# A change to a kernel

A Trainium2 kernel in Tile for eight cores. Each change is traced through the code before it is run; then its result is given, and at the end why.

## The inputs

From the reference program:

~~~python
kernel_name = 'mk_adaln_d1_jaxref_r8_a389e4'
~~~

The reference program's inputs, by name, type and shape, before any split over the cores:

~~~text
L0_attn_x: bfloat16 [16, 512, 128]
L0_attn_wq: bfloat16 [128, 128]
L0_attn_bq: bfloat16 [128]
L0_attn_wk: bfloat16 [128, 128]
L0_attn_bk: bfloat16 [128]
L0_attn_wv: bfloat16 [128, 128]
L0_attn_bv: bfloat16 [128]
L0_attn_wo: bfloat16 [128, 128]
L0_attn_bo: bfloat16 [128]
L0_ffn_gate_w: bfloat16 [8, 128]
L0_ffn_w1: bfloat16 [8, 128, 128]
L0_ffn_w2: bfloat16 [8, 128, 128]
L0_ffn_w3: bfloat16 [8, 128, 128]
L0_ffn_w1s: bfloat16 [1, 128, 128]
L0_ffn_w2s: bfloat16 [1, 128, 128]
L0_ffn_w3s: bfloat16 [1, 128, 128]
L0_c: bfloat16 [16, 128]
L0_wmod: bfloat16 [128, 768]
~~~

## The kernel

This version passes the check below.

~~~python
from contextlib import ExitStack
from concourse import bass_isa, mybir
import concourse.bass as bass
import concourse.tile as tile
from concourse.libnrt import ArmIdentity
from concourse.replica_groups import get_dma_mask_from_physical
F32 = mybir.dt.float32
BF16 = mybir.dt.bfloat16
ACTF = mybir.ActivationFunctionType
ALU = mybir.AluOpType
AX = mybir.AxisListType
ET = mybir.EngineType
PSUM = bass.MemoryType.PSUM
NB = 2
S = 512
D = 128
H = 16
NW = 8
PAD = 32
NE = 8
BIG = -1.0e30
L_HI, L_LO = 1.0e28, 1.0e-30
SHIFT = 40.0
EPS = 1e-5
SCALE = 8 ** -0.5
NC = 8
ARMS = 256
def _chip(k):
    a = ArmIdentity(k, n=ARMS)
    return [m for m in range(ARMS) if m // 128 == k // 128 and ArmIdentity(m, n=ARMS).pa.rid == a.pa.rid]
_ROUTES = {}
def _route(k, rank):
    if (k, rank) not in _ROUTES:
        src = ArmIdentity(k, n=ARMS).pa
        to = next(a.pa for a in (ArmIdentity(m, n=ARMS) for m in _chip(k)) if a.logical % NC == rank)
        _ROUTES[k, rank] = to, (get_dma_mask_from_physical(src.phys, to.phys) if src.phys != to.phys else 0)
    return _ROUTES[k, rank]
def input_shard_spec():
    c8 = ("core_a", "core_b", "hbm")
    return {"L0_attn_x": (c8, None, None), "L0_c": (c8, None)}
def kernel(tc, ins, outs):
    with ExitStack() as ctx:
        _body(ctx, tc, tc.nc, ins, outs[0])
def _body(ctx, tc, nc, ins, out):
    ent = ctx.enter_context
    cst = ent(tc.tile_pool(name="cst", bufs=1))
    wk = ent(tc.tile_pool(name="wk", bufs=2))
    sp = ent(tc.tile_pool(name="sp", bufs=2, space=PSUM))
    mp = ent(tc.tile_pool(name="mp", bufs=2, space=PSUM))
    pp = ent(tc.tile_pool(name="pp", bufs=2, space=PSUM))
    V, A, T, G = nc.vector, nc.scalar, nc.tensor, nc.gpsimd
    def ct(name, shape, dt=BF16):
        return cst.tile(shape, dt, name=name)
    x = ins["L0_attn_x"]
    xl0 = ct("xl0", [128, 4, D])
    xt = [ct(f"xt{b}", [128, 4, D]) for b in range(NB)]
    cc_ = ct("cc", [128, 2])
    cols = ct("cols", [128, 4])
    gwT = ct("gwT", [128, 8])
    wmod = ct("wmod", [128, 768])
    wsq = ct("wsq", [128, 4, 128])
    w1 = ct("w1", [128, NE + 1, 128])
    w2 = ct("w2", [128, NE + 1, 128])
    w3 = ct("w3", [128, NE + 1, 128])
    ident = ct("ident", [128, 128])
    sel = ct("sel", [128, 64])
    amask = ct("amask", [128, 3, 128])
    bmask = ct("bmask", [128, 8, 64])
    hmask = ct("hmask", [128, 8], F32)
    hmaskw = ct("hmaskw", [128, 8, 64])
    ones1 = ct("ones1", [1, 128])
    onesq = ct("onesq", [128, 128])
    zer = ct("zer", [128, 512])
    epst = ct("epst", [128, 1], F32)
    colf = ct("colf", [128, 4], F32)
    mod = ct("mod", [128, 6, 2], F32)
    gsc = ct("gsc", [128, 2, 2], F32)
    wT = ct("wT", [128, 4, 128])
    sc = ct("sc", [128, 2], F32)
    schi = ct("schi", [128, 2])
    sclo = ct("sclo", [128, 2])
    woG = [ct(f"woG{b}", [128, 128]) for b in range(NB)]
    w2G = [ct(f"w2G{b}", [128, NE + 1, 128]) for b in range(NB)]
    gbr = ct("gbr", [128, 2, 128])
    brow = [ct(f"brow{b}", [1, 128]) for b in range(NB)]
    hT = [ct(f"hT{b}", [128, S + 2 * PAD]) for b in range(NB)]
    kT = [ct(f"kT{b}", [128, S + 2 * PAD]) for b in range(NB)]
    q = [ct(f"q{b}", [128, S]) for b in range(NB)]
    qx = [ct(f"qx{b}", [128, NW, 8, 64]) for b in range(NB)]
    vt = [ct(f"vt{b}", [128, NW, 8, 18]) for b in range(NB)]
    onz = [ct(f"onz{i}", [128, 2, 8, 16]) for i in range(2)]
    rla = ct("rla", [128, NB, NW, 8], F32)
    oT = [ct(f"oT{b}", [128, S]) for b in range(NB)]
    y = [ct(f"y{b}", [128, 4, 128], F32) for b in range(NB)]
    h2T = [ct(f"h2T{b}", [128, 4, 128]) for b in range(NB)]
    gg = [ct(f"gg{b}", [128, 4, 2, 128]) for b in range(NB)]
    gT = [ct(f"gT{b}", [128, 2, 512]) for b in range(NB)]
    gbs = [ct(f"gbs{b}", [128, NE + 1, 512]) for b in range(NB)]
    xg = [ct(f"xg{b}", [128, NE + 1, 512]) for b in range(NB)]
    ob = [ct(f"ob{b}", [128, 4, 128]) for b in range(NB)]
    xh = {k: ct(f"xh{k}", [128, 4, 128]) for k in ("a0", "a1", "m0", "m1")}
    st = {k: ct(f"st{k}", [128, 4, 6], F32) for k in xh}
    mv = {k: ct(f"mv{k}", [128, 4, 2], F32) for k in xh}
    rs = {k: ct(f"rs{k}", [128, 4], F32) for k in xh}
    nm = {k: ct(f"nm{k}", [128, 4], F32) for k in xh}
    def dma(o, i):
        nc.sync.dma_start(out=o, in_=i)
    def loads():
        xa = x[0].rearrange("(j p) d -> p j d", p=128)
        dma(xl0[:, 0:2], xa[:, 0:2])
        dma(cc_[:], ins["L0_c"].rearrange("b d -> d b"))
        dma(wmod[:, 0:256], ins["L0_wmod"][:, 0:256])
        dma(xl0[:, 2:4], xa[:, 2:4])
        dma(wsq[:, 0, :], ins["L0_attn_wq"][:, :])
        dma(wsq[:, 1, :], ins["L0_attn_wk"][:, :])
        dma(cols[:, 0:1], ins["L0_attn_bq"].rearrange("(d o) -> d o", o=1))
        dma(cols[:, 1:2], ins["L0_attn_bk"].rearrange("(d o) -> d o", o=1))
        dma(wsq[:, 2, :], ins["L0_attn_wv"][:, :])
        dma(xt[1][:], x[1].rearrange("(p j) d -> p j d", j=4))
        dma(wmod[:, 256:768], ins["L0_wmod"][:, 256:768])
        dma(wsq[:, 3, :], ins["L0_attn_wo"][:, :])
        dma(cols[:, 2:3], ins["L0_attn_bv"].rearrange("(d o) -> d o", o=1))
        dma(cols[:, 3:4], ins["L0_attn_bo"].rearrange("(d o) -> d o", o=1))
        dma(xt[0][:], x[0].rearrange("(p j) d -> p j d", j=4))
        dma(gwT[:], ins["L0_ffn_gate_w"].rearrange("e d -> d e"))
        for t, n in ((w1, "w1"), (w3, "w3"), (w2, "w2")):
            dma(t[:, 0, :], ins["L0_ffn_" + n + "s"][0])
            dma(t[:, 1:9, :], ins["L0_ffn_" + n].rearrange("e d h -> d e h"))
    def consts1():
        V.memset(zer[:], 0.0)
        V.memset(epst[:], EPS)
        G.memset(ident[:], 0.0)
        G.affine_select(out=ident[:], in_=ident[:], pattern=[[-1, 128]], compare_op=ALU.not_equal,
                        fill=1.0, base=0, channel_multiplier=1)
        V.memset(ones1[:], 1.0)
        V.memset(onesq[:], 1.0)
        V.memset(amask[:, 1, :], SHIFT / SCALE / -BIG)
        V.tensor_tensor(sel[:], ident[:, 0:64], ident[:, 64:128], ALU.add)
        V.tensor_scalar(bmask[:], sel[:].unsqueeze(1).to_broadcast([128, 8, 64]), BIG, None, ALU.mult)
        for hb in (0, 64):
            am = amask[hb:hb + 64, 1, :]
            G.affine_select(out=am, in_=am, pattern=[[1, 128]], compare_op=ALU.is_ge,
                            fill=1.0, base=0, channel_multiplier=-1)
            G.affine_select(out=am, in_=am, pattern=[[-1, 128]], compare_op=ALU.is_ge,
                            fill=1.0, base=64, channel_multiplier=1)
        for t in (hT[0], kT[0]):
            G.memset(t[:, 0:PAD], 0.0)
            G.memset(t[:, PAD + S:], 0.0)
        G.tensor_copy(amask[:, 0, :], amask[:, 1, :])
        G.memset(amask[:, 0, 0:32], 1.0)
        G.tensor_copy(amask[:, 2, :], amask[:, 1, :])
        G.memset(amask[:, 2, 96:128], 1.0)
        for b in range(NB):
            G.memset(vt[b][:, :, :, 16:17], 1.0)
            V.memset(gg[b][:], 0.0)
        for t in onz:
            G.memset(t[:], 0.0)
        for t in (hT[1], kT[1]):
            G.memset(t[:, 0:PAD], 0.0)
            G.memset(t[:, PAD + S:], 0.0)
    def consts2():
        V.tensor_reduce(hmask[:], sel[:].rearrange("p (j d) -> p j d", d=8), AX.X, ALU.add)
        V.tensor_copy(hmaskw[:], hmask[:].unsqueeze(2).to_broadcast([128, 8, 64]))
    def bn(k, src, js):
        for j in js:
            V.bn_stats(st[k][:, j, :], src[:, j, :])
    def aggr(k, js):
        for j in js:
            V.bn_aggr(mv[k][:, j, :], st[k][:, j, :])
    def rstd(k, js):
        sl = slice(js[0], js[-1] + 1)
        A.activation(rs[k][:, sl], mv[k][:, sl, 1], ACTF.Ln, bias=epst[:])
        A.activation(rs[k][:, sl], rs[k][:, sl], ACTF.Exp, scale=-0.5)
    nwt = {}
    def newton(k):
        if k not in nwt:
            nwt[k] = [ct(f"{n}{k}", [128, 4], F32) for n in ("nu", "num", "ny", "nt")]
        u, um, yy, t = nwt[k]
        I32 = mybir.dt.int32
        out = [
            lambda: V.tensor_scalar(u[:], mv[k][:, :, 1], EPS, None, ALU.add),
            lambda: V.tensor_scalar(um[:], u[:], -0.5, None, ALU.mult),
            lambda: V.tensor_scalar(t[:].bitcast(I32), u[:].bitcast(I32), 1, None, ALU.logical_shift_right),
            lambda: V.tensor_scalar(yy[:].bitcast(I32), t[:].bitcast(I32), -1, 0x5f3759df, ALU.mult, ALU.add),
        ]
        for i in range(3):
            dst = rs[k] if i == 2 else yy
            out += [
                lambda: V.tensor_tensor(t[:], yy[:], yy[:], ALU.mult),
                lambda: V.tensor_tensor(t[:], t[:], um[:], ALU.mult),
                lambda dst=dst: V.scalar_tensor_tensor(dst[:], t[:], 1.5, yy[:], ALU.add, ALU.mult),
            ]
        return out
    def norm_v(k, src, js):
        for j in js:
            V.tensor_scalar(xh[k][:, j, :], src[:, j, :], mv[k][:, j, 0:1], rs[k][:, j:j + 1],
                            ALU.subtract, ALU.mult)
    def norm_g(k, src, js):
        sl = slice(js[0], js[-1] + 1)
        G.tensor_tensor(nm[k][:, sl], mv[k][:, sl, 0], rs[k][:, sl], ALU.mult)
        G.tensor_scalar(nm[k][:, sl], nm[k][:, sl], -1.0, None, ALU.mult)
        for j in js:
            G.tensor_scalar(xh[k][:, j, :], src[:, j, :], rs[k][:, j:j + 1], nm[k][:, j:j + 1],
                            ALU.mult, ALU.add)
    def xposes(k, js):
        ps = mp.tile([128, 4, 128], BF16, name="xhT", tag="m")
        for j in js:
            T.transpose(ps[:, j, :], xh[k][:, j, :], ident[:])
        return ps
    def silu_c1():
        A.activation(sc[:], cc_[:], ACTF.Exp, scale=-1.0)
        V.tensor_scalar(sc[:], sc[:], 1.0, None, ALU.add)
    def silu_c2():
        V.reciprocal(sc[:], sc[:])
    def silu_c3():
        V.tensor_tensor(schi[:], sc[:], cc_[:], ALU.mult)
    def silu_c4():
        V.tensor_tensor(sc[:], sc[:], cc_[:], ALU.mult)
    def silu_c5():
        V.tensor_tensor(sclo[:], sc[:], schi[:], ALU.subtract)
    mod2 = []
    fil = []
    def fill(n):
        if not fil:
            fil.append(pp.tile([128, 512], F32, name="fil", tag="po"))
        for _ in range(n):
            T.matmul(fil[0][:], lhsT=zer[:, 0:128], rhs=zer[:], start=True, stop=True)
    def mod_mm(blks, parts, pool, tag):
        ps = pool.tile([128, 6, 2], F32, name="mod_ps", tag=tag)
        for blk in blks:
            for k, s in enumerate(parts):
                T.matmul(ps[:, blk, :], lhsT=wmod[:, blk * 128:(blk + 1) * 128], rhs=s[:],
                         start=k == 0, stop=k == len(parts) - 1)
        return ps
    def qkv_half(h):
        cs = slice(PAD + 256 * h, PAD + 256 * h + 256)
        pq = mp.tile([128, 256], F32, name="pqh", tag="m")
        pk = mp.tile([128, 256], F32, name="pkh", tag="m")
        T.matmul(pk[:], lhsT=wT[:, 1, :], rhs=hT[0][:, cs], start=True, stop=True)
        T.matmul(pq[:], lhsT=wT[:, 0, :], rhs=hT[0][:, cs], start=True, stop=True)
        V.tensor_scalar(kT[0][:, cs], pk[:], colf[:, 1:2], None, ALU.add)
        A.activation(q[0][:, 256 * h:256 * h + 256], pq[:], ACTF.Identity, bias=colf[:, 0:1])
    def v_mm(b, w0, w1_):
        pv = mp.tile([128, 4, 8, 16], F32, name="pvp", tag="m")
        for w in range(w0, w1_):
            T.matmul(pv[:, w - w0], lhsT=hT[b][:, 64 * w:64 * w + 128], rhs=wT[:, 2, :], start=True, stop=True)
        return pv
    def qx_w(b, w, eng=V):
        eng.tensor_tensor(qx[b][:, w], q[b][:, 64 * w:64 * w + 64].unsqueeze(1).to_broadcast([128, 8, 64]),
                          hmaskw[:], ALU.mult)
    ptile, po_t = {}, {}
    def qk(g):
        b, w = divmod(g, NW)
        s = sp.tile([128, 2, 512], F32, name="s", tag="s")
        var = 0 if w == 0 else (2 if w == NW - 1 else 1)
        for gr in range(2):
            r = slice(64 * gr, 64 * gr + 64)
            T.matmul(s[:, gr, :], lhsT=kT[b][r, 64 * w:64 * w + 128], rhs=qx[b][r, w], start=True, stop=False)
        for gr in range(2):
            r = slice(64 * gr, 64 * gr + 64)
            T.matmul(s[:, gr, :], lhsT=amask[r, var, :], rhs=bmask[r], start=False, stop=True)
        return s
    def qk_exp(g):
        s = qk(g)
        p = wk.tile([128, 1024], BF16, name="p", tag="p", bufs=4)
        A.activation(p[:], s[:], ACTF.Exp, scale=SCALE)
        ptile[g] = p
    def slow_window(g):
        s = qk(g)
        sb = wk.tile([128, 1024], F32, name="slow_s", tag="slow_s", bufs=1)
        mx = wk.tile([128, 1024], F32, name="slow_m", tag="slow_m", bufs=1)
        V.tensor_copy(sb[:], s[:].rearrange("p g n -> p (g n)"))
        G.partition_all_reduce(mx[:], sb[:], 128, bass_isa.ReduceOp.max)
        V.tensor_tensor(sb[:], sb[:], mx[:], ALU.subtract)
        p = wk.tile([128, 1024], BF16, name="p", tag="p", bufs=4)
        A.activation(p[:], sb[:], ACTF.Exp, scale=SCALE)
        ptile[g] = p
    def pv(g):
        b, w = divmod(g, NW)
        if w % 2 == 0:
            po_t[g // 2] = pp.tile([128, 2, 8, 17], F32, name="po", tag="po")
        po = po_t[g // 2]
        for i in range(8):
            T.matmul(po[:, w % 2, i, :], lhsT=ptile[g][:, 128 * i:128 * i + 128], rhs=vt[b][:, w, i, 0:17],
                     start=True, stop=True)
    def onorm(pr):
        b, w2_ = divmod(pr, 4)
        po = po_t[pr]
        r_ = rla[:, b, 2 * w2_:2 * w2_ + 2, :]
        V.reciprocal(r_, po[:, :, :, 16])
        on = onz[pr % 2]
        for hh in range(2):
            r = slice(64 * hh, 64 * hh + 64)
            V.tensor_tensor(on[r, :, :, 8 * hh:8 * hh + 8], po[r, :, :, 8 * hh:8 * hh + 8],
                            r_[r].unsqueeze(3).to_broadcast([64, 2, 8, 8]), ALU.mult)
    def otr(pr):
        b, w2_ = divmod(pr, 4)
        pt = mp.tile([128, 2, 64], F32, name="pt", tag="m")
        for wi in range(2):
            T.matmul(pt[:, wi, :], lhsT=onz[pr % 2][:, wi], rhs=sel[:], start=True, stop=True)
        V.tensor_copy(oT[b][:, 128 * w2_:128 * w2_ + 128], pt[:])
    wog = ct("wog", [128, 2, 128])
    dg = ct("dg", [128, 2, 128])
    bg = ct("bg", [128, 2])
    ga_ = ct("gabs", [128, 2, 2], F32)
    def gates0():
        V.tensor_copy(mod[:, 2:6, :], mod2[0][:, 2:6, :])
        V.tensor_copy(colf[:, 2:4], cols[:, 2:4])
        G.tensor_scalar(mod[:, 4, :], mod[:, 4, :], 1.0, None, ALU.add)
        gv = mod[:].rearrange("p (a k) b -> p a k b", k=3)[:, :, 2, :]
        G.tensor_scalar(gsc[:], gv, 0.0, 2.0, ALU.is_ge, ALU.mult)
        G.tensor_scalar(gsc[:], gsc[:], -1.0, None, ALU.add)
        G.tensor_tensor(ga_[:], gv, gsc[:], ALU.mult)
        G.tensor_scalar(ga_[:], ga_[:], 0.25, None, ALU.max)
        G.tensor_tensor(gsc[:], gsc[:], ga_[:], ALU.mult)
        for b in range(NB):
            G.tensor_scalar(wog[:, b, :], wsq[:, 3, :], gsc[:, 0, b:b + 1], 0.0, ALU.mult, ALU.add)
        G.tensor_tensor(bg[:], gsc[:, 0, :], colf[:, 3:4].to_broadcast([128, 2]), ALU.mult)
    def gates_dg():
        for b in range(NB):
            G.tensor_scalar(dg[:, b, :], ident[:], gsc[:, 1, b:b + 1], 0.0, ALU.mult, ALU.add)
    def gates1():
        wps = mp.tile([128, 2, 128], BF16, name="wps", tag="m")
        for b in range(NB):
            T.transpose(wps[:, b, :], wog[:, b, :], ident[:])
        for b in range(NB):
            V.tensor_copy(woG[b][:], wps[:, b, :])
    def gates2():
        bps = mp.tile([1, 2, 128], F32, name="bps", tag="m")
        for b in range(NB):
            T.matmul(bps[:, b, :], lhsT=cols[:, 2:3], rhs=woG[b][:], start=True, stop=False)
            T.matmul(bps[:, b, :], lhsT=bg[:, b:b + 1], rhs=ident[:], start=False, stop=True)
        for b in range(NB):
            V.tensor_copy(brow[b][:], bps[:, b, :])
    def gates3():
        gps = mp.tile([128, 2, 128], F32, name="gps", tag="m")
        T.matmul(gps[:], lhsT=onesq[:], rhs=dg[:], start=True, stop=True)
        V.tensor_copy(gbr[:], gps[:])
    def w2g(b):
        G.tensor_tensor(w2G[b][:], w2[:], gbr[:, b, :].unsqueeze(1).to_broadcast([128, NE + 1, 128]), ALU.mult)
    def attn_out(b):
        py = mp.tile([128, 4, 128], F32, name="py", tag="m")
        oTv = oT[b][:].rearrange("d (p j) -> d j p", j=4)
        T.matmul(py[:], lhsT=ones1[:], rhs=brow[b][:].unsqueeze(1).to_broadcast([1, 4, 128]), start=True, stop=False,
                 skip_group_check=True)
        for j in range(4):
            T.matmul(py[:, j, :], lhsT=oTv[:, j, :], rhs=woG[b][:], start=False, stop=True, skip_group_check=True)
        V.tensor_tensor(y[b][:], py[:], xt[b][:], ALU.add)
    def h2(b, ps):
        A.activation(h2T[b][:], ps[:], ACTF.Identity, bias=mod[:, 3, b:b + 1], scale=mod[:, 4, b:b + 1])
    rt = {}
    for b in range(NB):
        rt[b] = [ct(f"{n}{b}", [128, 4, 8], F32) for n in ("lgs", "m8", "e", "se", "tanh")] + [ct(f"ss{b}", [128, 4], F32)]
    def route1(b):
        lg = mp.tile([128, 4, 8], F32, name="lg", tag="m")
        for j in range(4):
            T.matmul(lg[:, j, :], lhsT=h2T[b][:, j, :], rhs=gwT[:], start=True, stop=True)
        lgs, m8, e, se, t, ss = rt[b]
        V.tensor_copy(lgs[:], lg[:])
        for j in range(4):
            V.max(m8[:, j, :], lgs[:, j, :])
        V.tensor_tensor(e[:], lgs[:], m8[:, :, 0:1].to_broadcast([128, 4, 8]), ALU.subtract)
    def route2(b, tanh):
        lgs, m8, e, se, t, ss = rt[b]
        if not tanh:
            A.activation(e[:], e[:], ACTF.Exp)
        else:
            A.activation(t[:], e[:], ACTF.Tanh, scale=-0.5)
            V.tensor_scalar(e[:], t[:], -1.0, 1.0, ALU.mult, ALU.add)
            V.tensor_scalar(t[:], t[:], 1.0, None, ALU.add)
            V.reciprocal(t[:], t[:])
            V.tensor_tensor(e[:], e[:], t[:], ALU.mult)
        V.tensor_tensor(se[:], lgs[:], m8[:, :, 1:2].to_broadcast([128, 4, 8]), ALU.is_ge)
        V.tensor_reduce(ss[:], e[:], AX.X, ALU.add)
        V.tensor_tensor(se[:], se[:], e[:], ALU.mult)
        V.reciprocal(ss[:], ss[:])
        V.tensor_tensor(gg[b][:].rearrange("p j h (i c) -> p j h i c", c=32)[:, :, :, :, 0],
                        se[:].rearrange("p j (h i) -> p j h i", h=2),
                        ss[:].unsqueeze(2).unsqueeze(3).to_broadcast([128, 4, 2, 4]), ALU.mult)
    def gate_rows(b):
        gp = mp.tile([128, 2, 4, 128], BF16, name="gp", tag="m")
        for h in range(2):
            for j in range(4):
                T.transpose(gp[:, h, j, :], gg[b][:, j, h, :], ident[:])
        V.tensor_copy(gT[b][:], gp[:].rearrange("p h j d -> p h (j d)"))
    def gate_bc(b, e):
        h, i = divmod(e - 1, 4)
        G.partition_broadcast(gbs[b][:, e, :], gT[b][32 * i:32 * i + 1, h, :])
    def xg_sb(b, e):
        V.tensor_tensor(xg[b][:, e], h2T[b][:].rearrange("p j d -> p (j d)"), gbs[b][:, e], ALU.mult)
    def mk_xg(b, e):
        gb = mp.tile([128, 4, 128], BF16, name="gb", tag="m")
        for j in range(4):
            T.transpose(gb[:, j, :], gg[b][:, j, (e - 1) // 4, 32 * ((e - 1) % 4):32 * ((e - 1) % 4) + 1].to_broadcast([128, 128]), ident[:])
        V.tensor_tensor(xg[b][:, e].rearrange("p (j d) -> p j d", j=4), h2T[b][:], gb[:], ALU.mult)
    aps, sls, a3s = {}, {}, {}
    def up(u, evac):
        b, e = divmod(u, NE + 1)
        a = sp.tile([128, 2, 512], F32, name="a", tag="s")
        rhs = h2T[b][:].rearrange("p j d -> p (j d)") if e == 0 else xg[b][:, e]
        T.matmul(a[:, 0, :], lhsT=w1[:, e, :], rhs=rhs, start=True, stop=True)
        T.matmul(a[:, 1, :], lhsT=w3[:, e, :], rhs=rhs, start=True, stop=True)
        sl = wk.tile([128, 512], BF16, name="sl", tag="sl", bufs=3)
        A.activation(sl[:], a[:, 0, :], ACTF.Silu)
        a3 = a[:, 1, :]
        if evac:
            a3t = wk.tile([128, 512], BF16, name="a3", tag="a3", bufs=3)
            A.copy(a3t[:], a3)
            a3 = a3t[:]
        sls[u], a3s[u] = sl, a3
    acc = {}
    prs = {}
    def prod(u):
        if u not in prs:
            prs[u] = wk.tile([128, 512], BF16, name="pr", tag="pr", bufs=4)
        V.tensor_tensor(prs[u][:], a3s[u], sls[u][:], ALU.mult)
    def down(u):
        b, e = divmod(u, NE + 1)
        pr = prs[u]
        if e == 0 and b not in acc:
            acc[b] = pp.tile([128, 4, 128], F32, name="acc", tag="po")
        for j in range(4):
            T.matmul(acc[b][:, j, :], lhsT=pr[:, 128 * j:128 * j + 128], rhs=w2G[b][:, e, :],
                     start=(e == 0 and j == 0), stop=(e == NE), skip_group_check=True)
    def fin(b):
        V.tensor_tensor(ob[b][:], acc[b][:], y[b][:], ALU.add)
    every = [ct(f"every{b}", [128, NC, 512]) for b in range(NB)]
    ov = out.rearrange("(r b) (p j) d -> b p r (j d)", b=2, j=4)
    def send(cc, b):
        for arm in tc.SwitchCoreId([ET.Pool], n=ARMS):
            rank = arm.logical % NC
            if rank:
                to, mask = _route(int(arm), 0)
                cc.remote_dma(every[b][:, rank, :], ob[b][:].rearrange("p j d -> p (j d)"),
                              remote_sem=cc.sems[b], pid=to.pnc, routing_id=to.rid, dma_engine_mask=mask)
            else:
                if b == 0:
                    cc.wait_entry_barrier(synchronizes=[every[0][:], every[1][:]])
                total = sum(_route(k, 0)[1].bit_count() for k in _chip(int(arm)) if k != int(arm))
                cc.wait_inc(cc.sems[b], total, acquire=[every[b][:, 1:, :]])
        nc.sync.dma_start(out=ov[b][:, 0:1, :], in_=ob[b][:].rearrange("p (o j) d -> p o (j d)", o=1))
        nc.sync.dma_start(out=ov[b][:, 1:, :], in_=every[b][:, 1:, :])
    with tc.manual_schedule(engines={ET.PE, ET.Activation, ET.DVE, ET.Pool, ET.SP}):
        A.preload_act_table_set("natural_log_exp_and_others")
        loads()
        consts1()
        AJ, BJ = (0, 1), (2, 3)
        bn("a0", xl0, AJ)
        silu_c1()
        aggr("a0", AJ)
        silu_c2()
        rstd("a0", AJ)
        silu_c3()
        norm_v("a0", xl0, AJ)
        bn("a0", xl0, BJ)
        aggr("a0", BJ)
        fill(8)
        ps = mod_mm((0, 1), (schi,), mp, "m")
        V.tensor_scalar(mod[:, 1, :], ps[:, 1, :], 1.0, None, ALU.add)
        V.tensor_copy(mod[:, 0, :], ps[:, 0, :])
        xA = xposes("a0", AJ)
        wps = sp.tile([128, 4, 128], BF16, name="wT_ps", tag="s")
        for i in range(2):
            T.transpose(wps[:, i, :], wsq[:, i, :], ident[:])
        fill(4)
        rstd("a0", BJ)
        A.activation(hT[0][:, PAD:PAD + 256], xA[:, 0:2, :], ACTF.Identity, bias=mod[:, 0, 0:1], scale=mod[:, 1, 0:1])
        V.tensor_copy(wT[:, 0:2, :], wps[:, 0:2, :])
        V.tensor_copy(colf[:, 0:2], cols[:, 0:2])
        norm_v("a0", xl0, BJ)
        consts2()
        qkv_half(0)
        xB = xposes("a0", BJ)
        T.transpose(wps[:, 2, :], wsq[:, 2, :], ident[:])
        silu_c4()
        qx_w(0, 0)
        silu_c5()
        for j in range(4):
            V.bn_stats(st["a1"][:, j, :], xt[1][:, j, :])
        mod2.append(mod_mm((2, 3, 4, 5), (schi, sclo), pp, "po"))
        fill(4)
        A.activation(hT[0][:, PAD + 256:PAD + 512], xB[:, 2:4, :], ACTF.Identity, bias=mod[:, 0, 0:1], scale=mod[:, 1, 0:1])
        qk_exp(0)
        qx_w(0, 1)
        V.tensor_copy(wT[:, 2, :], wps[:, 2, :])
        gates0()
        aggr("a1", (0, 1, 2, 3))
        qkv_half(1)
        pva = v_mm(0, 0, 3)
        qk_exp(1)
        V.tensor_copy(vt[0][:, 0:3, :, 0:16], pva[:, 0:3])
        for w in range(4, 8):
            qx_w(0, w, G)
        gates_dg()
        for b in range(NB):
            G.memset(every[b][:].bitcast(F32), 0.0)
        qx_w(0, 3)
        pvb = v_mm(0, 3, 7)
        V.tensor_copy(vt[0][:, 3:7, :, 0:16], pvb[:])
        pvc = v_mm(0, 7, 8)
        V.tensor_copy(vt[0][:, 7, :, 0:16], pvc[:, 0])
        J4 = (0, 1, 2, 3)
        xs = {}
        def b1_hT():
            A.activation(hT[1][:, PAD:PAD + S].rearrange("d (p j) -> d j p", j=4), xs["a1"][:], ACTF.Identity,
                         bias=mod[:, 0, 1:2], scale=mod[:, 1, 1:2])
        def b1_q():
            pq = mp.tile([128, 512], F32, name="pq", tag="m")
            T.matmul(pq[:], lhsT=wT[:, 0, :], rhs=hT[1][:, PAD:PAD + S], start=True, stop=True)
            A.activation(q[1][:], pq[:], ACTF.Identity, bias=colf[:, 0:1])
        def b1_k():
            pk = mp.tile([128, 512], F32, name="pk", tag="m")
            T.matmul(pk[:], lhsT=wT[:, 1, :], rhs=hT[1][:, PAD:PAD + S], start=True, stop=True)
            V.tensor_scalar(kT[1][:, PAD:PAD + S], pk[:], colf[:, 1:2], None, ALU.add)
        def b1_v(i):
            pvx = v_mm(1, 4 * i, 4 * i + 4)
            A.copy(vt[1][:, 4 * i:4 * i + 4, :, 0:16], pvx[:])
        def xp(k):
            xs[k] = xposes(k, J4)
        def qx1():
            for w in range(2, 8):
                qx_w(1, w, G)
            qx_w(1, 0)
            qx_w(1, 1)
        def lnstat(k, src):
            bn(k, src, J4)
            aggr(k, J4)
        viol = ct("viol", [128, 4], F32)
        violb = ct("violb", [128, 1])
        flag = ct("flag", [1, 1], mybir.dt.int32)
        def guard_flag():
            V.tensor_reduce(viol[:, 0:1], rla[:], AX.XYZ, ALU.max)
            V.tensor_reduce(viol[:, 1:2], rla[:], AX.XYZ, ALU.min)
            V.tensor_scalar(viol[:, 2:3], viol[:, 0:1], L_HI, None, ALU.is_gt)
            V.scalar_tensor_tensor(violb[:], viol[:, 1:2], L_LO, viol[:, 2:3], ALU.is_lt, ALU.add)
            fp = mp.tile([1, 1], F32, name="fp", tag="m")
            T.matmul(fp[:], lhsT=violb[:], rhs=onesq[:, 0:1], start=True, stop=True)
            V.tensor_copy(flag[:], fp[:])
        mid = {
            0: [lambda: qx_w(0, 2)],
            6: [lambda: rstd("m0", J4), lambda: norm_v("m0", y[0], J4)],
            7: [lambda: h2(0, xs["m0"])],
        }
        extra = {
            0: [lambda: rstd("a1", J4), lambda: norm_v("a1", xt[1], J4)],
            1: [lambda: xp("a1"), b1_hT, gates1],
            2: [b1_q, b1_k, qx1, gates2],
            3: [lambda: b1_v(0), lambda: b1_v(1), gates3, lambda: w2g(0), lambda: w2g(1)],
            5: [lambda: attn_out(0), lambda: lnstat("m0", y[0])],
            6: [lambda: xp("m0")],
            7: [lambda: route1(0), lambda: route2(0, False)],
        }
        for i in range(9):
            if 0 < i < 8:
                qk_exp(2 * i)
            for f in mid.get(i, []):
                f()
            if i >= 2:
                otr(i - 2)
            if 0 < i < 8:
                qk_exp(2 * i + 1)
            if i >= 1:
                pv(2 * i - 2)
                pv(2 * i - 1)
                onorm(i - 1)
            for f in extra.get(i, []):
                f()
        cc = ctx.enter_context(tc.collective(replica_groups=[list(range(NC))],
                                             shared_outs=[every[0][:], every[1][:]], sems=2))
        NU = 2 * (NE + 1)
        EV = lambda u: u < 9 or u % 3 == 1
        def early_experts():
            up(0, EV(0))
            mk_xg(0, 1)
            prod(0)
            up(1, EV(1))
            mk_xg(0, 2)
        guard_flag()
        early_experts()
        otr(7)
        gate_rows(0)
        attn_out(1)
        prod(1)
        down(0)
        for e in range(3, 9):
            gate_bc(0, e)
        bad = nc.values_load(flag[0:1, 0:1], engines=[ET.PE, ET.Activation, ET.DVE, ET.Pool], min_val=0, max_val=512)
        with tc.If(bad > 0, preferred_fallthrough_block=False):
            for g in range(16):
                slow_window(g)
                pv(g)
                if g % 2:
                    onorm(g // 2)
                    otr(g // 2)
            attn_out(0)
            attn_out(1)
            lnstat("m0", y[0])
            for f in newton("m0"):
                f()
            norm_v("m0", y[0], J4)
            xp("m0")
            h2(0, xs["m0"])
            route1(0)
            route2(0, True)
            early_experts()
            gate_rows(0)
            prod(1)
            down(0)
            for e in range(3, 9):
                gate_bc(0, e)
        nt = newton("m1")
        lnstat("m1", y[1])
        work = {
            1: nt[0:7],
            2: nt[7:] + [lambda: norm_v("m1", y[1], J4)],
            3: [lambda: xp("m1")],
            4: [lambda: h2(1, xs["m1"]), lambda: route1(1)],
            5: [lambda: route2(1, True), lambda: gate_rows(1)] + [lambda e=e: gate_bc(1, e) for e in range(3, 9)],
        }
        xg_sb(0, 3)
        for u in range(1, NU + 1):
            if u + 1 < NU:
                up(u + 1, EV(u + 1))
            if u < NU:
                n = u + 3
                if n < NU and n % 9 != 0:
                    (mk_xg if n % 9 < 3 else xg_sb)(*divmod(n, 9))
                if u > 1:
                    prod(u)
            for f in work.get(u, []):
                f()
            if u > 1:
                down(u - 1)
            if u - 1 == 8:
                fin(0)
                send(cc, 0)
        fin(1)
        send(cc, 1)
~~~

## The check

Each version is built for the chip and then run in the instruction-level simulator with its race detector on. The run must end, and the outputs must be finite and agree with the reference within bounds. A version can fail by a data race, a semaphore race, a deadlock, NaN or inf, wrong values, a read of memory that it has not written, or a refusal by the build. The simulator fills memory that was never written with NaN and refuses most reads of bytes that still belong to an earlier tile. Tile gives a tile its slot at its first write; tiles of one tag take their slots in the order in which the code first writes them, while other ready work may be reordered; a deadlock over slots is found when the kernel is built.

## Change 1, to the kernel above

~~~diff
--- before.py
+++ after.py
@@ -46,8 +46,8 @@
     cst = ent(tc.tile_pool(name="cst", bufs=1))
     wk = ent(tc.tile_pool(name="wk", bufs=2))
     sp = ent(tc.tile_pool(name="sp", bufs=2, space=PSUM))
-    mp = ent(tc.tile_pool(name="mp", bufs=2, space=PSUM))
-    pp = ent(tc.tile_pool(name="pp", bufs=2, space=PSUM))
+    mp = ent(tc.tile_pool(name="mp", bufs=3, space=PSUM))
+    pp = ent(tc.tile_pool(name="pp", bufs=1, space=PSUM))
     V, A, T, G = nc.vector, nc.scalar, nc.tensor, nc.gpsimd
     def ct(name, shape, dt=BF16):
         return cst.tile(shape, dt, name=name)
@@ -219,12 +219,10 @@
     def silu_c5():
         V.tensor_tensor(sclo[:], sc[:], schi[:], ALU.subtract)
     mod2 = []
-    fil = []
     def fill(n):
-        if not fil:
-            fil.append(pp.tile([128, 512], F32, name="fil", tag="po"))
+        f = mp.tile([128, 512], F32, name="fil", tag="m")
         for _ in range(n):
-            T.matmul(fil[0][:], lhsT=zer[:, 0:128], rhs=zer[:], start=True, stop=True)
+            T.matmul(f[:], lhsT=zer[:, 0:128], rhs=zer[:], start=True, stop=True)
     def mod_mm(blks, parts, pool, tag):
         ps = pool.tile([128, 6, 2], F32, name="mod_ps", tag=tag)
         for blk in blks:
@@ -418,7 +416,8 @@
         b, e = divmod(u, NE + 1)
         pr = prs[u]
         if e == 0 and b not in acc:
-            acc[b] = pp.tile([128, 4, 128], F32, name="acc", tag="po")
+            acc[b] = (pp.tile([128, 4, 128], F32, name="acc", tag="po") if b == 0 else
+                      mp.tile([128, 4, 128], F32, name="acc", tag="m"))
         for j in range(4):
             T.matmul(acc[b][:, j, :], lhsT=pr[:, 128 * j:128 * j + 128], rhs=w2G[b][:, e, :],
                      start=(e == 0 and j == 0), stop=(e == NE), skip_group_check=True)
@@ -440,7 +439,7 @@
                 cc.wait_inc(cc.sems[b], total, acquire=[every[b][:, 1:, :]])
         nc.sync.dma_start(out=ov[b][:, 0:1, :], in_=ob[b][:].rearrange("p (o j) d -> p o (j d)", o=1))
         nc.sync.dma_start(out=ov[b][:, 1:, :], in_=every[b][:, 1:, :])
-    with tc.manual_schedule(engines={ET.PE, ET.Activation, ET.DVE, ET.Pool, ET.SP}):
+    with tc.manual_schedule(engines={ET.Activation, ET.Pool, ET.SP}):
         A.preload_act_table_set("natural_log_exp_and_others")
         loads()
         consts1()
@@ -477,7 +476,7 @@
         silu_c5()
         for j in range(4):
             V.bn_stats(st["a1"][:, j, :], xt[1][:, j, :])
-        mod2.append(mod_mm((2, 3, 4, 5), (schi, sclo), pp, "po"))
+        mod2.append(mod_mm((2, 3, 4, 5), (schi, sclo), mp, "m"))
         fill(4)
         A.activation(hT[0][:, PAD + 256:PAD + 512], xB[:, 2:4, :], ACTF.Identity, bias=mod[:, 0, 0:1], scale=mod[:, 1, 0:1])
         qk_exp(0)
@@ -548,7 +547,8 @@
             3: [lambda: b1_v(0), lambda: b1_v(1), gates3, lambda: w2g(0), lambda: w2g(1)],
             5: [lambda: attn_out(0), lambda: lnstat("m0", y[0])],
             6: [lambda: xp("m0")],
-            7: [lambda: route1(0), lambda: route2(0, False)],
+            7: [lambda: route1(0)],
+            8: [lambda: onorm(7), lambda: route2(0, False)],
         }
         for i in range(9):
             if 0 < i < 8:
@@ -562,7 +562,8 @@
             if i >= 1:
                 pv(2 * i - 2)
                 pv(2 * i - 1)
-                onorm(i - 1)
+                if i < 8:
+                    onorm(i - 1)
             for f in extra.get(i, []):
                 f()
         cc = ctx.enter_context(tc.collective(replica_groups=[list(range(NC))],
@@ -582,8 +583,7 @@
         attn_out(1)
         prod(1)
         down(0)
-        for e in range(3, 9):
-            gate_bc(0, e)
+        fill(6)
         bad = nc.values_load(flag[0:1, 0:1], engines=[ET.PE, ET.Activation, ET.DVE, ET.Pool], min_val=0, max_val=512)
         with tc.If(bad > 0, preferred_fallthrough_block=False):
             for g in range(16):
@@ -606,8 +606,8 @@
             gate_rows(0)
             prod(1)
             down(0)
-            for e in range(3, 9):
-                gate_bc(0, e)
+        for e in range(3, 9):
+            gate_bc(0, e)
         nt = newton("m1")
         lnstat("m1", y[1])
         work = {
~~~

### Trace

1. The diff, hunk by hunk.
 - Pools: `mp` goes from 2 to 3 slots (tag "m") and `pp` from 2 to 1 (tag "po").
 - `fill`: each call now takes a fresh `fil` tile [128,512] F32 from `mp`, tag "m", in place of one shared tile in `pp`.
 - `down`: `acc[0]` stays in `pp` tag "po"; `acc[1]` moves to `mp` tag "m".
 - `manual_schedule`: PE and DVE leave the engine set.
 - The second `mod_mm` result moves from `pp`/"po" to `mp`/"m".
 - `extra`: `route2(0, False)` moves from trip 7 to trip 8, after `onorm(7)`; the loop's own `onorm(i - 1)` is guarded by `i < 8`.
 - Before the If, six `gate_bc(0, e)` give way to `fill(6)`.
 - The six `gate_bc(0, e)` that ended the If body now stand once, after it.

2. PSUM space. An `sp` tile [128,2,512] F32 is 4096 bytes, two banks; two slots make 4 banks. `mp` now takes 3 banks, since its largest tiles are 2048 bytes. `pp` takes 1 bank: `po` is 2·8·17·4 = 1088 bytes padded to a bank, and `acc` is 2048 bytes. The sum is 4 + 3 + 1 = 8 banks, and the Trainium skill's PSUM page gives 8 per partition. It fits exactly. SBUF does not change.

3. `fill` and `mod2` on tag "m". Does some run of tiles need a fourth slot before any can be released? Around the second `mod_mm` the first writes run: pkh and pqh of `qkv_half(0)`, `xB`, the second `mod_ps`, then `fil`. pkh is freed by the `V.tensor_scalar` into `kT[0]`, pqh by the activation into `q[0]`. Held together are `xB`, `mod_ps` and `fil`, which is three. `fil` has no reader, so it is released after its four matmuls. The next tile, pkh of `qkv_half(1)`, can take that slot. `xB` is freed by the activation into `hT[0]`, and `mod_ps` by `V.tensor_copy(mod[:, 2:6, :], mod2[0][:, 2:6, :])`. Those readers need nothing from a later "m" tile. The earlier group `fil`, `mod_ps`, `xA`, `fil` also drains: the first `fil` has no reader and the first `mod_ps` is read by two vector copies. No cycle here. The operands are unchanged: `zer` is zeroed by `V.memset(zer[:], 0.0)` before any `fill`.

4. `po` in the main loop with one slot. Trip i=1: `pv(0)` makes and writes `po_t[0]`, `pv(1)` fills its second half, and `onorm(0)` reads it. Trip i=2: `pv(2)` writes `po_t[1]`, which must wait for `onorm(0)`. That waits on no later `po`, so it goes on. Middle trip i=5: `pv(8)`, `pv(9)`, `onorm(4)`, likewise. Last trip i=8: `pv(14)` and `pv(15)` write `po_t[7]`, and `extra[8]` runs `onorm(7)`. The last `po` is released there. The loop costs overlap but closes.

5. The moved `onorm(7)` and `route2`. Does `otr(7)` or `guard_flag` come before `onorm(7)`? Both are written after the loop, and `onorm(7)` is inside trip 8, so `rla` and `onz[1]` are written first in program order. `route2(0, False)` reads `e` and `lgs`, both written by `route1(0)` in trip 7; `gate_rows(0)` reads `gg[0]` after the loop. With PE and DVE unpinned, data dependences through these tiles still order the accesses. Closed.

6. `acc[1]` in "m". It is first written by `down(9)` at u=10 and read last by `fin(1)`. From there two "m" slots serve `mk_xg`, `xposes`, `lg` and `gp`, each of which has its evacuation right after it. Two slots were the passing count for that tag, and `acc[1]` asks for nothing inside them. Closed.

7. `gate_bc(0, e)` after the If. It reads `gT[0]`, written by `gate_rows(0)` before the If and again inside it when it is taken. `gbs[0][:, 3]` is then written before `xg_sb(0, 3)` reads it, later in the text. Inside the If only `mk_xg(0, 1)` and `mk_xg(0, 2)` run, and they use `gg`, not `gbs`. `fill(6)` takes one "m" slot before the If and leaves no reader. Closed.

8. `acc[0]` across the If. Before the If, `down(0)` runs with `e == 0 and b not in acc`, so `acc[0] = pp.tile(... tag="po")` is made, and its four matmuls are the first writes. It follows `po_t[7]`, which `onorm(7)` has released, so `acc[0]` takes the only "po" slot.
 The last uses of `acc[0]` are `down(1)` to `down(8)` in the later loop and `V.tensor_tensor(ob[b][:], acc[b][:], y[b][:], ALU.add)` in `fin(0)`, which runs at u=9. Its release therefore stands after the If.

9. What asks for "po" inside the If? The body runs `slow_window(g)` and `pv(g)` for g = 0..15. At g=0, `w % 2 == 0`, so `po_t[0] = pp.tile([128, 2, 8, 17], F32, name="po", tag="po")` is a new tile, and the eight matmuls of `pv(0)` are its first write. Before the change there were two slots: `acc[0]` held one, and the eight `po` tiles of the If took turns in the other, each freed by `onorm`. Now the count is one slot, held by `acc[0]`, and one more is wanted.

10. Can the scheduler escape? Could `acc[0]` be first written later, with PE unpinned? Tiles of one tag are first written in code order, and `down(0)` before the If precedes every `po` of the If. Could `acc[0]` be released early? The If body itself holds `down(0)` after the windows, which writes the same `acc[0]` because `b not in acc` is false, and `fin(0)` reads it after the If. Could `fin(0)` be moved ahead? It needs `down(8)`, which adds to the same `acc[0]` that the If's own `down(0)` writes and so stays behind the If, and an If is scheduled as one unit that outside instructions cannot enter. So `pv(0)` in the If waits for the release of `acc[0]`, whose release waits for instructions behind the If, which wait for `pv(0)`. That is a cycle.

11. Does it matter that `bad` is 0 in an ordinary run? Slots are assigned when the kernel is built, and the If body is built whatever `bad` turns out to be. The cycle therefore exists without the branch being taken.

12. Weighing. Steps 2 to 7 close. Steps 8 to 11 leave one fault, certain on every schedule: one "po" slot is asked to hold `acc[0]` and the slow path's `po` together. It is met at build, ahead of any simulation, so a deadlock over slots is the forecast.

Verdict before the run: it deadlocks (chance of passing: 3 in 100).

### Result

The version deadlocked.

~~~text
concourse.bass_interp.DeadlockException: Deadlock detected!
Tile po_907 (needed by I-908, InstMatmult from kernel.py::282) is waiting for a slot of tag 'po' (without tag= or offset=, a tile's tag is its name) of pool 'pp' (bufs=1); all of that tag's slots are held by acc_869.
Tile slow_s_1017 (needed by I-1019, InstTensorCopy from kernel.py::270) is waiting for a slot of tag 'slow_s' (without tag= or offset=, a tile's tag is its name) of pool 'wk' (bufs=1); all of that tag's slots are held by slow_s_996.
Tile s_1060 (needed by I-1061, InstMatmult from kernel.py::256) is waiting for a slot of tag 's' (without tag= or offset=, a tile's tag is its name) of pool 'sp' (bufs=2); all of that tag's slots are held by s_1012, s_1039.
Tile p_1001 (needed by I-1002, InstActivation from kernel.py::274) is waiting for a slot of tag 'p' (without tag= or offset=, a tile's tag is its name) of pool 'wk' (bufs=4); all of that tag's slots are held by p_905, p_926, p_953, p_974.
If the tiles on a line above must be live at the same time, raise bufs= for their tag or give some of them another tag.
Core 0, ins I-909, InstMatmult from kernel.py::282 deadlocked waiting for instruction I-908, InstMatmult from kernel.py::282 to start in instruction I-909
Core 0, ins I-910, InstMatmult from kernel.py::282 deadlocked waiting for instruction I-908, InstMatmult from kernel.py::282 to start in instruction I-910
Core 0, ins I-912, InstMatmult from kernel.py::282 deadlocked waiting for instruction I-911, InstMatmult from kernels/tile_own_5
~~~

## Trying a fix

Steps 8 to 10 found it: `po_907` is the slow path's first `po`, and `acc_869`, that is `acc[0]`, holds the only `pp` slot until `fin(0)`. The `slow_s`, `s` and `p` lines follow from it. The slow `po` needs a slot elsewhere; "m" has three.

~~~diff
--- before.py
+++ after.py
@@ -274,8 +274,8 @@
         A.activation(p[:], sb[:], ACTF.Exp, scale=SCALE)
         ptile[g] = p
-    def pv(g):
+    def pv(g, pool=pp, tag="po"):
         b, w = divmod(g, NW)
         if w % 2 == 0:
-            po_t[g // 2] = pp.tile([128, 2, 8, 17], F32, name="po", tag="po")
+            po_t[g // 2] = pool.tile([128, 2, 8, 17], F32, name="po", tag=tag)
         po = po_t[g // 2]
         for i in range(8):
@@ -589,5 +589,5 @@
             for g in range(16):
                 slow_window(g)
-                pv(g)
+                pv(g, mp, "m")
                 if g % 2:
                     onorm(g // 2)
~~~

The slow path now asks `pp` for nothing, so `acc[0]` may span the If. In "m" each `po` ends at `onorm`, ahead of its pair's `pt`, and three slots cover both. A `po` takes 1088 bytes, inside the 2048-byte slot, so the total stays at 8 banks. What remains is a fault that the build stop hid, chiefly from PE and DVE leaving the pinned set; that risk is moderate to small. Chance of passing: 85 in 100.

The patched version passed the check.

The run confirms that moving the slow path's `po` to "m" removes the slot cycle. It does not show that the branch was taken or its values checked, and the patched version was not run on a chip. In the If, `po` now shares three slots with `pt` and the other "m" tiles; nothing of the change is taken back. Putting `acc[0]` in `mp`, as for `acc[1]`, would also leave the `pp` slot to `po`; that was not run.

## Why change 1 failed

A tile takes its slot at its first write, as the check states, and keeps it until its last access, since its release depends on all of its accesses. A tile used before an If, and after it by an instruction that cannot be moved ahead of the If, therefore keeps its slot through it, and what the body makes in the same tag needs another. Before the change `pp` had `bufs=2`, so the slow path's `po` tiles took turns in the second slot.

On a chip. The build stops while the instructions are being ordered, so no program exists and nothing reaches a chip.

The trace in hindsight. Step 10 decided it, on the counts of steps 8 and 9. The forecast and its cause are right, but some side statements are false. Step 6 says that after `down(9)` at u=10 two "m" slots serve `mk_xg`, `xposes`, `lg` and `gp`. In the code, batch 1's `xposes`, `lg` and `gp` come at u=3 to 5 and its two `mk_xg` calls at u=7 and 8, so no "m" tile is first written after `acc[1]`, and the step closes all the more easily. Nor is each of these tiles evacuated right after it: `xp("m1")` at u=3 is read by `h2` at u=4, with no other "m" tile between. Step 3 speaks of two vector copies of the first `mod_ps`, but one of the two reads is the `V.tensor_scalar` that adds 1.0, which does not alter the count. That the branch need not be taken follows from the check's statement that a deadlock over slots is found when the kernel is built. The patched version keeps `pp` at one slot, `mp` at three and the moved `onorm(7)`, so its passing run agrees with the closings of steps 2 to 7.

To carry over. When a pool's slot count is cut or tiles move to another tag, list for each tag the tiles live across a conditional block and those first written inside it, the rarely taken path included; a tile held across the block and one made inside it need separate slots.
